# A change to a kernel

A Trainium2 kernel in raw Bass for eight cores. Each change is traced through the code before it is run; then its result is given, and at the end why.

## The inputs

From the reference program:

~~~python
kernel_name = 'mk_sandwich_d1_jaxref_r8_26dc1e'
~~~

The reference program's inputs, by name, type and shape, before any split over the cores:

~~~text
L0_attn_x: float32 [16, 512, 128]
L0_attn_Wq: float32 [128, 128]
L0_attn_Wk: float32 [128, 128]
L0_attn_Wv: float32 [128, 128]
L0_attn_lambda_params: float32 [4]
L0_attn_g1: float32 [128]
L0_attn_g2: float32 [8]
L0_attn_g3: float32 [128]
L0_attn_W1: float32 [128, 128]
L0_attn_W2: float32 [128, 128]
L0_ffn_w1_w: float32 [512, 128]
L0_ffn_w1_s: float32 [512]
L0_ffn_w2_w: float32 [512, 128]
L0_ffn_w2_s: float32 [512]
L0_ffn_h1_w: float32 [512, 512]
L0_ffn_h1_s: float32 [512]
L0_ffn_h2_w: float32 [512, 512]
L0_ffn_h2_s: float32 [512]
L0_ffn_w3_w: float32 [128, 512]
L0_ffn_w3_s: float32 [128]
~~~

## The kernel

This version passes the check below. Parts that the changes do not touch are left out, as marked.

~~~python
import concourse.bass as bass
from concourse import mybir
from contextlib import ExitStack
def layer_program(nc, x, wqk1, w23, rows, columns, f12_t, h1_t, h2_t, out):
    f32 = mybir.dt.float32
    f32r = mybir.dt.float32r
    ALU = mybir.AluOpType
    ACT = mybir.ActivationFunctionType
    X_AXIS = mybir.AxisListType.X
    TOKENS, E = x.shape
    PT = 128
    TILES = TOKENS // PT
    PAIR = 2
    PAIRS = TILES // PAIR
    PTOK = PAIR * PT
    H = 16
    HD = E // H
    HALF = HD // 2
    DH = h1_t.shape[1]
    NC = DH // PT
    QK = 2 * E
    KV = HD * HD
    KV_RING = 2
    MISC_BANKS = 2
    FFN_BANKS = 3
    W_RING = 4
    EPS = 2.0 ** -23
    LN_EPS = 1e-5
    LAMBDA_INIT = 0.2
    SCALE = (E // 2) ** -0.5
    EXP_AND_LN, GELU_AND_TANH = "natural_log_exp_and_others", "gelu_and_others"
# ... lines 32 to 34 left out
    with ctx:
        def sb(name, shape, dt=f32):
            return ctx.enter_context(nc.sbuf_tensor(name, shape, dt))
        def sem(name):
            return ctx.enter_context(nc.semaphore(name))
# ... lines 40 to 60 left out
        centre = sb("centre", [PT, PT])
        gained_centre = sb("gained_centre", [PT, PT])
        names = ("f12", "h1", "h2")
        w_cols = dict(f12=2 * DH, h1=NC * DH, h2=NC * DH)
        w_full = {n: sb(n + "_full", [PT, w_cols[n]]) for n in names}
        w_hi = {n: sb(n + "_hi", [PT, w_cols[n]], f32r) for n in names}
        w_dram = dict(f12=f12_t, h1=h1_t.rearrange("(k p) o -> p k o", p=PT),
                      h2=h2_t.rearrange("(k p) o -> p k o", p=PT))
        rest_sums = sb("rest_sums", [PT, len(names)])
        rest_sum = sb("rest_sum", [PT, 1])
        rest_total = sb("rest_total", [PT, 1])
        has_rests = sb("has_rests", [PT, 1], mybir.dt.int32)
        xs = sb("xs", [PT, TILES, E])
        norms = ("in", "attn", "mid", "ffn")
        in_parts = sb("in_parts", [PT, TILES, 6])
        in_stats = sb("in_stats", [PT, TILES, 2])
        ln_ss = {n: sb("squares_" + n, [PT, TILES]) for n in norms[1:]}
        ln_rstd = {n: sb("rstd_" + n, [PT, TILES]) for n in norms}
        ln_arg = {n: sb("arg_" + n, [PT, TILES]) for n in norms}
        minus_half = sb("minus_half", [PT, TILES])
        eps_col = sb("eps_col", [PT, 1])
        xn = sb("xn", [PT, TILES, E])
        exp_part = sb("exp_part", [PT, 2, PAIR, QK])
        qkv_sb = sb("qkv_sb", [PT, TILES, 3 * E])
        kv_sb = sb("kv_sb", [PT, TILES, KV])
        kv_prods = sb("kv_prods", [PT, KV_RING, KV * H])
        w_prods = sb("w_prods", [PT, W_RING, H * KV])
        attn_sq = sb("attn_sq", [PT, TILES, E])
        head_ss = sb("head_ss", [PT, TILES, H])
# ... lines 90 to 98 left out
        x1 = sb("x1", [PT, TILES, E])
        x_t = sb("x_t", [E, TOKENS])
        attn_3t = sb("attn_3t", [E, TOKENS])
        mlp_t = x_t
        xn2_hi = sb("xn2_hi", [E, TOKENS], f32r)
        xn2_lo = sb("xn2_lo", [E, TOKENS], f32r)
        layers = ("gate", "h1", "h2")
        act_full = {n: sb(n + "_act", [PT, 2, NC, PTOK]) for n in layers}
        act_hi = {n: sb(n + "_act_hi", [PT, 2, NC, PTOK], f32r) for n in layers[:2]}
        act_lo = {n: sb(n + "_act_lo", [PT, 2, NC, PTOK], f32r) for n in layers[:2]}
        qkv_ps = ctx.enter_context(nc.psum_tensor("qkv_ps", [PT, PAIR, 512], f32))
        attn_ps = ctx.enter_context(nc.psum_tensor("attn_ps", [PT, 512], f32))
        misc_ps = ctx.enter_context(nc.psum_tensor("misc_ps", [PT, MISC_BANKS, 512], f32))
        ffn_ps = ctx.enter_context(nc.psum_tensor("ffn_ps", [PT, FFN_BANKS, 512], f32))
        ffn_banks = [ffn_ps[:, b, :] for b in range(FFN_BANKS)] + [qkv_ps[:, b, :] for b in range(PAIR)]
        def each(name, n):
            return [sem(f"{name}_{i}") for i in range(n)]
        x_loaded = each("x_loaded", PAIRS)
        wqk1_loaded, w23_loaded = sem("wqk1_loaded"), sem("w23_loaded")
        rows_loaded, columns_loaded = sem("rows_loaded"), sem("columns_loaded")
        w_loaded = {n: sem(n + "_loaded") for n in names}
        out_stored = sem("out_stored")
        ident_step = sem("ident_step")
# ... lines 122 to 130 left out
        gained_centre_ready = sem("gained_centre_ready")
        projections_ps = sem("projections_ps")
        projections_ready = sem("projections_ready")
        w3_scaled = sem("w3_scaled")
        w23_sum_ready = sem("w23_sum_ready")
        w23_mean_ready = sem("w23_mean_ready")
        w23_ready = sem("w23_ready")
        w_hi_ready = {n: sem(n + "_hi_ready") for n in names}
        rest_sums_ready = sem("rest_sums_ready")
        rest_sum_ready = sem("rest_sum_ready")
        rest_total_ready = sem("rest_total_ready")
        flag_ready = sem("flag_ready")
        parts_ready = sem("parts_ready")
        stats_ready = {n: sem("stats_ready_" + n) for n in norms}
        arg_ready = {n: sem("arg_ready_" + n) for n in norms}
        small_ready = sem("small_ready")
        rstd_ready = {n: sem("rstd_ready_" + n) for n in norms}
        x_t_ps = sem("x_t_ps")
        x_t_ready = each("x_t_ready", PAIRS)
        qkv_ps_ready = sem("qkv_ps_ready")
# ... lines 151 to 158 left out
        attn_ready = sem("attn_ready")
        attn_sq_ready = sem("attn_sq_ready")
# ... lines 161 to 186 left out
        y_ps = sem("y_ps")
        out_ready = sem("out_ready")
        def tiles(p):
            return range(PAIR * p, PAIR * p + PAIR)
        def pair(p):
            return slice(PAIR * p, PAIR * p + PAIR)
        def columns_of(p):
            return slice(p * PTOK, (p + 1) * PTOK)
        def gate_uses(p):
            return [(what, p, j) for j in range(NC) for what in ("f1", "f2")]
        def hidden_uses(what, p):
            return [(what, p, j) for j in range(NC)]
        MISC_USES = [
            ("projections", 0), ("x_t", 0), ("x_t", 1), ("x_t", 2), ("x_t", 3), ("attn_3t", 0), ("mlp", 0),
            ("block", 0), ("attn_3t", 1), ("mlp", 1), ("block", 1), ("xn2_t", 0), ("attn_3t", 2), ("xn2_t", 1),
            ("mlp", 2), ("block", 2), ("attn_3t", 3), ("mlp", 3), ("xn2_t", 2), ("block", 3), ("xn2_t", 3), ("y", 0),
            ("y", 1), ("y", 2), ("y", 3), ("y_second", PAIRS - 1)]
        FFN_USES = [
            *gate_uses(0), ("f1", 1, 0), ("f2", 1, 0), ("f1", 1, 1), ("h1", 0, 0), ("f2", 1, 1), ("f1", 1, 2),
            ("f2", 1, 2), ("h1", 0, 1), ("h1", 0, 2), ("f1", 1, 3), ("h1", 0, 3), ("f2", 1, 3), ("h2", 0, 0),
            ("h1", 1, 0), ("f1", 2, 0), ("f2", 2, 0), ("f1", 2, 1), ("h2", 0, 1), ("f2", 2, 1), ("h1", 1, 1),
            ("f1", 2, 2), ("h1", 1, 2), ("f2", 2, 2), ("h1", 1, 3), ("f1", 2, 3), ("f2", 2, 3), ("h2", 0, 2),
            ("h2", 1, 0), ("h2", 0, 3), ("f1", 3, 0), ("h1", 2, 0), ("f2", 3, 0), ("f1", 3, 1), ("f2", 3, 1),
# ... lines 210 to 212 left out
            ("h2", 3, 3)]
        def misc_bank(what, p):
            return misc_ps[:, MISC_USES.index((what, p)) % MISC_BANKS, :]
        def y_bank(p, t):
            return misc_bank("y_second" if p == PAIRS - 1 and t % PAIR else "y", p)
        def ffn_bank(what, p, j):
            return ffn_banks[FFN_USES.index((what, p, j)) % len(ffn_banks)][:, :PTOK]
        def wait_misc_bank_read(pe, what, p):
            place = MISC_USES.index((what, p)) - MISC_BANKS
            if place >= 0:
                before, b = MISC_USES[place]
                if before in ("x_t", "attn_3t"):
                    pe.wait_ge(dict(x_t=x_t_ready, attn_3t=attn_3t_ready)[before][b], 1)
                else:
                    pe.wait_ge(dict(projections=projections_ready, mlp=mlp_ready, block=x1_ready, xn2_t=xn2_lo_ready,
                                    y=out_ready)[before], b + 1)
        def wait_ffn_bank_read(pe, what, p, j):
            place = FFN_USES.index((what, p, j)) - len(ffn_banks)
            if place >= 0:
                before, b, j_before = FFN_USES[place]
                reader = dict(f1=silu_ready, f2=full_ready["gate"], h1=full_ready["h1"], h2=full_ready["h2"])[before]
                pe.wait_ge(reader, NC * b + j_before + 1)
            elif place >= FFN_BANKS - len(ffn_banks):
                pe.wait_ge(qkv_ready, PAIRS)
        def take_projections(engine, copy):
            engine.wait_ge(projections_ps, 1)
            bank = misc_bank("projections", 0)
            copy(wqkv_centred[:, 0:QK], bank[:, 0:QK], (1.0 + EPS) ** -0.5)
            copy(wqkv_centred[:, QK:], bank[:, QK:3 * E], (1.0 + EPS) ** -0.5 * SCALE).then_inc(projections_ready, 1)
        def take_kv_products(engine, compute, t):
            p = t // PAIR
            engine.wait_ge(elu_ready, p + 1)
            if t >= KV_RING:
                engine.wait_ge(kv_ready, t - KV_RING + 1)
            k_ap = qkv_sb[:, t, E:QK].rearrange("p (e h) -> p e h", h=H)[:, None, :, :].broadcast_to([PT, HD, HD, H])
            v_ap = qkv_sb[:, t, QK:].rearrange("p (d h) -> p d h", h=H)[:, :, None, :].broadcast_to([PT, HD, HD, H])
            compute.tensor_tensor(kv_prods[:, t % KV_RING, :].rearrange("p (d e h) -> p d e h", d=HD, e=HD),
                                  k_ap, v_ap, ALU.mult).then_inc(kv_prods_ready[t], 1)
        def take_w_products(engine, compute, t):
            engine.wait_ge(kv_ready, t + 1)
            if t >= W_RING:
                engine.wait_ge(attn_ready, t - W_RING + 1)
            q_ap = qkv_sb[:, t, 0:E].rearrange("p (h e) -> p h e", e=HD)[:, :, None, :].broadcast_to([PT, H, HD, HD])
            kv_ap = kv_sb[:, t, :].rearrange("p (d e) -> p d e", d=HD)[:, None, :, :].broadcast_to([PT, H, HD, HD])
            compute.tensor_tensor(w_prods[:, t % W_RING, :].rearrange("p (h d e) -> p h d e", h=H, d=HD),
                                  q_ap, kv_ap, ALU.mult).then_inc(w_prods_ready[t], 1)
        def take_heads(engine, compute, p):
            engine.wait_ge(attn_gained, p + 1)
            engine.wait_ge(head_rstd_ready, p + 1)
            compute.tensor_tensor(attn_2[:, pair(p), :].rearrange("p t (h d) -> p t h d", d=HD),
                                  attn_u[:, pair(p), :].rearrange("p t (h d) -> p t h d", d=HD),
                                  head_rstd[:, pair(p), :, None].broadcast_to([PT, PAIR, H, HD]), ALU.mult
                                  ).then_inc(attn_2_ready[p], 1)
        def take_token_gains(engine, compute, p):
            engine.wait_ge(attn_2_ready[p], 1)
            engine.wait_ge(gains_ready, 2)
            compute.tensor_tensor(attn_2g[:, pair(p), :], attn_2[:, pair(p), :],
                                  token_gain[:, None, :].broadcast_to([PT, PAIR, E]), ALU.mult
                                  ).then_inc(attn_2g_ready[p], 1)
        def take_low(engine, compute, name, p, j):
            engine.wait_ge(hi_ready[name, p % 2][j], p // 2 + 1)
            compute.tensor_tensor(act_lo[name][:, p % 2, j, :], act_full[name][:, p % 2, j, :],
                                  act_hi[name][:, p % 2, j, :].bitcast(f32), ALU.subtract
                                  ).then_inc(lo_ready[name, p % 2][j], 1)
        def must_wait_sums(t, by_dve):
            return t > 0 and ((t - 1) in W_SUMS_ON_DVE) != by_dve
        attn_of_pair = attn_ps[:, 0:PTOK].rearrange("p (t e) -> p t e", e=E)
        def tile_of(bank, t):
            return bank[:, (t % PAIR) * E:(t % PAIR + 1) * E]
        W_SUMS_ON_DVE = (6, 7)
        W_SUMS_ON_PE = [t for t in range(TILES) if t not in W_SUMS_ON_DVE]
        block = ctx.enter_context(nc.Block())
        @block.sync
        def _(sp):
# ... lines 287 to 297 left out
            for p in range(PAIRS):
                sp.wait_ge(out_ready, p + 1)
                sp.dma_start(out_v[:, pair(p), :], x1[:, pair(p), :]).then_inc(out_stored, 16)
            sp.wait_ge(out_stored, 16 * PAIRS)
        @block.gpsimd
        def _(pool):
            def constants():
                nc.gpsimd.memset(ident[:, :], 0.0).then_inc(ident_step, 1)
                pool.wait_ge(ident_step, 1)
                nc.gpsimd.affine_select(out=ident[:, :], in_=ident[:, :], compare_op=ALU.not_equal, fill=1.0, base=0,
                                        pattern=[[-1, PT]], channel_multiplier=1).then_inc(ident_ready, 1)
                pool.wait_ge(ident_ready, 1)
                nc.gpsimd.tensor_scalar(centre[:, :], ident[:, :], -1.0 / E, None, ALU.add).then_inc(centre_ready, 1)
                nc.gpsimd.memset(minus_half[:, :], -0.5).then_inc(small_ready, 1)
                nc.gpsimd.memset(eps_col[:, :], EPS).then_inc(small_ready, 1)
                pool.wait_ge(small_ready, 2)
            def gains():
                pool.wait_ge(rows_loaded, 16)
                nc.gpsimd.tensor_scalar(head_gain[:, :].rearrange("p (h d) -> p h d", d=HD),
                                        g2_row[:, None, :].broadcast_to([PT, H, HD]),
                                        1.0 - LAMBDA_INIT, None, ALU.mult).then_inc(gains_ready, 1)
                nc.gpsimd.tensor_scalar(token_gain[:, :], g3_row, E ** 0.5, None, ALU.mult).then_inc(gains_ready, 1)
            def scales():
                pool.wait_ge(columns_loaded, 16)
                nc.gpsimd.tensor_scalar(half_f1_scale[:, :], f1_scale, 0.5, None, ALU.mult).then_inc(half_scale_ready, 1)
                pool.wait_ge(half_scale_ready, 1)
                nc.gpsimd.tensor_tensor(gate_scale[:, :], half_f1_scale[:, :], f2_scale, ALU.mult
                                        ).then_inc(scales_ready, 1)
            def rstd(name, p):
                pool.wait_ge(stats_ready[name], p + 1)
                eps = LN_EPS * EPS / (1.0 + EPS) if name == "in" else LN_EPS
                if name in ln_ss:
                    nc.gpsimd.tensor_scalar(ln_arg[name][:, pair(p)], ln_ss[name][:, pair(p)], 1.0 / E, eps,
                                            ALU.mult, ALU.add).then_inc(arg_ready[name], 1)
                else:
                    nc.gpsimd.tensor_scalar(ln_arg[name][:, pair(p)], in_stats[:, pair(p), 1], eps, None, ALU.add
                                            ).then_inc(arg_ready[name], 1)
                pool.wait_ge(arg_ready[name], p + 1)
                nc.gpsimd.tensor_tensor(ln_rstd[name][:, pair(p)], ln_arg[name][:, pair(p)], minus_half[:, pair(p)],
                                        ALU.pow).then_inc(rstd_ready[name], 1)
            def token_rstd(p):
                pool.wait_ge(tok_ss_ready, p + 1)
                nc.gpsimd.tensor_scalar(tok_arg[:, pair(p)], tok_ss[:, pair(p)], E * EPS, None, ALU.add
                                        ).then_inc(tok_arg_ready, 1)
                pool.wait_ge(tok_arg_ready, p + 1)
                nc.gpsimd.tensor_tensor(tok_rstd[:, pair(p)], tok_arg[:, pair(p)], minus_half[:, pair(p)], ALU.pow
                                        ).then_inc(tok_rstd_ready, 1)
            def lambda_identity():
                pool.wait_ge(lambda_ready, 1)
                nc.gpsimd.tensor_scalar(lam_ident[:, :], ident[:, :], minus_lambda, None, ALU.mult
                                        ).then_inc(lam_ident_ready, 1)
            def scale_w3():
                pool.wait_ge(w23_loaded, 16)
                nc.gpsimd.tensor_tensor(w23_sb[:, 1:, :], w23_sb[:, 1:, :],
                                        f3_scale_row[:, None, :].broadcast_to([PT, NC, E]), ALU.mult
                                        ).then_inc(w3_scaled, 1)
            def centre_w23():
                pool.wait_ge(w23_sum_ready, 1)
                nc.gpsimd.tensor_scalar(w23_mean[:, :], w23_sum[:, :], 1.0 / E, None, ALU.mult).then_inc(w23_mean_ready, 1)
                pool.wait_ge(w23_mean_ready, 1)
                nc.gpsimd.tensor_tensor(w23_centred[:, :, :], w23_sb[:, :, :],
                                        w23_mean[:, :, None].broadcast_to([PT, 1 + NC, E]), ALU.subtract
                                        ).then_inc(w23_ready, 1)
            def flag():
                pool.wait_ge(rest_sums_ready, len(names))
                nc.gpsimd.tensor_tensor(rest_sum[:, :], rest_sums[:, 0:1], rest_sums[:, 1:2], ALU.add
                                        ).then_inc(rest_sum_ready, 1)
                pool.wait_ge(rest_sum_ready, 1)
                nc.gpsimd.tensor_tensor(rest_sum[:, :], rest_sum[:, :], rest_sums[:, 2:3], ALU.add
                                        ).then_inc(rest_sum_ready, 1)
                pool.wait_ge(rest_sum_ready, 2)
                nc.gpsimd.partition_all_reduce(rest_total[:, :], rest_sum[:, :], PT, bass.bass_isa.ReduceOp.add
                                               ).then_inc(rest_total_ready, 1)
                pool.wait_ge(rest_total_ready, 1)
                nc.gpsimd.tensor_scalar(has_rests[:, :], rest_total[:, :], 0.0, None, ALU.is_gt).then_inc(flag_ready, 1)
            def kv_products(t):
                take_kv_products(pool, nc.gpsimd, t)
            def w_products(t):
                take_w_products(pool, nc.gpsimd, t)
            def heads(p):
                take_heads(pool, nc.gpsimd, p)
            def token_gains(p):
                take_token_gains(pool, nc.gpsimd, p)
            def low(name, p, j):
                take_low(pool, nc.gpsimd, name, p, j)
            constants(); gains(); rstd("in", 0); scale_w3(); rstd("in", 1); lambda_identity(); centre_w23()
            rstd("in", 2); scales(); kv_products(1); w_products(0); kv_products(3); rstd("in", 3); w_products(2)
            kv_products(5); flag(); token_gains(0); token_rstd(0); kv_products(6); w_products(5); token_gains(1)
            token_rstd(1); rstd("attn", 0); w_products(7); rstd("mid", 0); rstd("attn", 1); token_rstd(2)
            rstd("mid", 1); token_gains(3); token_rstd(3); low("gate", 0, 0); low("gate", 0, 1); low("gate", 0, 2)
            rstd("attn", 2); low("gate", 1, 0); rstd("mid", 2); low("h1", 0, 1); low("h1", 0, 2); low("gate", 1, 3)
            rstd("attn", 3); low("gate", 2, 0); rstd("mid", 3); low("h1", 1, 1); low("h1", 1, 2); low("gate", 2, 2)
            low("h1", 1, 3); low("gate", 2, 3); low("gate", 3, 0); rstd("ffn", 0); low("h1", 2, 1); low("h1", 2, 2)
            low("gate", 3, 1); rstd("ffn", 1); low("h1", 3, 0); low("h1", 3, 1); low("h1", 3, 2); low("h1", 3, 3)
            rstd("ffn", 2); rstd("ffn", 3)
        @block.scalar
        def _(act):
            def lambda_exp():
                act.wait_ge(lam_step, 1)
                nc.scalar.activation(lam_work[:, 2:4], lam_work[:, 0:2], ACT.Exp).then_inc(lam_exp, 1)
            def weights_high(k):
                n = names[k]
                act.wait_ge(w_loaded[n], 16)
                nc.scalar.activation(w_hi[n][:, :], w_full[n][:, :], ACT.Copy).then_inc(w_hi_ready[n], 1)
            def rests(k):
                n = names[k]
                low_halves = w_full[n][:, :].bitcast(mybir.dt.uint16)[:, 0::2]
                act.wait_ge(w_loaded[n], 16)
                if k > 0:
                    act.wait_ge(rest_sums_ready, k)
                nc.scalar.activation(act_full["h2"][:, :, :, :].rearrange("p i c s -> p (i c s)")[:, 0:w_cols[n]],
                                     low_halves, ACT.Copy, accum_out=rest_sums[:, k:k + 1]).then_inc(rest_sums_ready, 1)
            def copy_projections():
                take_projections(act, lambda to, ps, factor: nc.scalar.activation(to, ps, ACT.Copy, scale=factor))
            def copy_x_t(p):
                act.wait_ge(x_t_ps, p + 1)
                nc.scalar.activation(x_t[:, columns_of(p)], misc_bank("x_t", p)[:, 0:PTOK], ACT.Copy
                                     ).then_inc(x_t_ready[p], 1)
# ... lines 416 to 431 left out
            def squares(p):
                act.wait_ge(attn_ready, PAIR * p + PAIR)
                nc.scalar.activation(attn_sq[:, pair(p), :], attn_of_pair, ACT.Square).then_inc(attn_sq_ready, 1)
            def load_table(functions):
                nc.scalar.preload_act_table_set(functions)
            def head_rstd_of(p):
                if p == 0:
                    act.wait_ge(small_ready, 2)
                act.wait_ge(head_ss_ready, p + 1)
                nc.scalar.activation(head_ln[:, pair(p), :], head_ss[:, pair(p), :], ACT.Ln, bias=eps_col[:, 0:1],
                                     scale=1.0 / HD).then_inc(head_ln_ready, 1)
                act.wait_ge(head_ln_ready, p + 1)
                nc.scalar.activation(head_rstd[:, pair(p), :], head_ln[:, pair(p), :], ACT.Exp, scale=-0.5
                                     ).then_inc(head_rstd_ready, 1)
            def token_squares(p):
                act.wait_ge(attn_2_ready[p], 1)
                for t in tiles(p):
                    last = nc.scalar.activation(attn_u[:, t, :], attn_2[:, t, :], ACT.Square, accum_out=tok_ss[:, t:t + 1])
                last.then_inc(tok_ss_ready, 1)
            def copy_attn_3t(p):
                act.wait_ge(attn_3t_ps, p + 1)
                nc.scalar.activation(attn_3t[:, columns_of(p)], misc_bank("attn_3t", p)[:, 0:PTOK], ACT.Copy
                                     ).then_inc(attn_3t_ready[p], 1)
            def mlp_gelu(p):
                act.wait_ge(mlp_ps, p + 1)
                nc.scalar.activation(mlp_t[:, columns_of(p)], misc_bank("mlp", p)[:, 0:PTOK], ACT.Gelu
                                     ).then_inc(mlp_ready, 1)
            def xn2_high(p):
                act.wait_ge(xn2_t_ps, p + 1)
                nc.scalar.activation(xn2_hi[:, columns_of(p)], misc_bank("xn2_t", p)[:, 0:PTOK], ACT.Copy
                                     ).then_inc(xn2_hi_ready[p], 1)
            def block_squares(p):
                act.wait_ge(block_ps, p + 1)
                for t in tiles(p):
                    last = nc.scalar.activation(attn_sq[:, t, :], tile_of(misc_bank("block", p), t), ACT.Square,
                                                accum_out=ln_ss["attn"][:, t:t + 1])
                last.then_inc(stats_ready["attn"], 1)
# ... lines 469 to 488 left out
            def high(name, p, j):
                act.wait_ge(full_ready[name], NC * p + j + 1)
                nc.scalar.activation(act_hi[name][:, p % 2, j, :], act_full[name][:, p % 2, j, :], ACT.Copy
                                     ).then_inc(hi_ready[name, p % 2][j], 1)
# ... lines 493 to 522 left out
        def _(dve):
            def gain_centre():
                dve.wait_ge(centre_ready, 1)
                dve.wait_ge(columns_loaded, 16)
                nc.vector.tensor_scalar(gained_centre[:, :], centre[:, :], g1_col, None, ALU.mult
                                        ).then_inc(gained_centre_ready, 1)
            def copy_projections():
                take_projections(dve, lambda to, ps, factor: nc.vector.tensor_scalar(to, ps, factor, None, ALU.mult))
            def lambda_products():
                dve.wait_ge(rows_loaded, 16)
                nc.vector.tensor_tensor(lam_work[:, 0:2], lam_sb[:, 0:4:2], lam_sb[:, 1:4:2], ALU.mult
                                        ).then_inc(lam_step, 1)
# ... lines 535 to 541 left out
            def weights_high(k):
                n = names[k]
                dve.wait_ge(w_loaded[n], 16)
                nc.vector.tensor_copy(w_hi[n][:, :], w_full[n][:, :]).then_inc(w_hi_ready[n], 1)
            def copy_x_t(p):
                dve.wait_ge(x_t_ps, p + 1)
                nc.vector.tensor_copy(x_t[:, columns_of(p)], misc_bank("x_t", p)[:, 0:PTOK]).then_inc(x_t_ready[p], 1)
            def xn2_high(p):
                dve.wait_ge(xn2_t_ps, p + 1)
                nc.vector.tensor_copy(xn2_hi[:, columns_of(p)], misc_bank("xn2_t", p)[:, 0:PTOK]
                                      ).then_inc(xn2_hi_ready[p], 1)
            def copy_attn_3t(p):
                dve.wait_ge(attn_3t_ps, p + 1)
                nc.vector.tensor_copy(attn_3t[:, columns_of(p)], misc_bank("attn_3t", p)[:, 0:PTOK]
                                      ).then_inc(attn_3t_ready[p], 1)
            def w23_sum_of():
                dve.wait_ge(w3_scaled, 1)
                nc.vector.tensor_reduce(w23_sum[:, :], w23_sb[:, :, :], X_AXIS, ALU.add).then_inc(w23_sum_ready, 1)
            def statistics_in(p):
                dve.wait_ge(x_loaded[p], 16)
                for t in tiles(p):
                    last = nc.vector.bn_stats(in_parts[:, t, :], xs[:, t, :])
                last.then_inc(parts_ready, 1)
                dve.wait_ge(parts_ready, p + 1)
                for t in tiles(p):
                    last = nc.vector.bn_aggr(in_stats[:, t, :], in_parts[:, t, :])
                last.then_inc(stats_ready["in"], 1)
            def elu(p):
                dve.wait_ge(exp_ready, p + 1)
                qk = qkv_sb[:, pair(p), 0:QK]
                nc.vector.scalar_tensor_tensor(qk, exp_part[:, p % 2, :, :], -1.0, qk, ALU.add, ALU.max
                                               ).then_inc(elu_ready, 1)
            def kv_products(t):
                take_kv_products(dve, nc.vector, t)
            def kv_sums(t):
                dve.wait_ge(kv_prods_ready[t], 1)
                sums = nc.vector.tensor_reduce(kv_sb[:, t, :], kv_prods[:, t % KV_RING, :].rearrange("p (g h) -> p g h", h=H),
                                               X_AXIS, ALU.add)
                if t not in W_SUMS_ON_DVE:
                    sums.then_inc(kv_ready, 1)
                else:
                    sums.then_inc(kv_summed, 1)
                    dve.wait_ge(kv_summed, W_SUMS_ON_DVE.index(t) + 1)
                    dve.wait_ge(lambda_ready, 1)
                    half = kv_sb[:, t, :].rearrange("p (d e) -> p d e", e=HD)[:, :, HALF:]
                    nc.vector.tensor_scalar(half, half, minus_lambda, None, ALU.mult).then_inc(kv_ready, 1)
            def w_products(t):
                take_w_products(dve, nc.vector, t)
            def w_sums(t):
                if must_wait_sums(t, True):
                    dve.wait_ge(attn_ready, t)
                if t >= PAIR and t % PAIR == 0:
                    dve.wait_ge(attn_gained, t // PAIR)
                dve.wait_ge(w_prods_ready[t], 1)
                nc.vector.tensor_reduce(tile_of(attn_ps, t), w_prods[:, t % W_RING, :].rearrange("p (g e) -> p g e", e=HD),
                                        X_AXIS, ALU.add).then_inc(attn_ready, 1)
            def head_sums(p):
                dve.wait_ge(attn_sq_ready, p + 1)
                nc.vector.tensor_reduce(head_ss[:, pair(p), :],
                                        attn_sq[:, pair(p), :].rearrange("p t (h d) -> p t h d", d=HD), X_AXIS, ALU.add
                                        ).then_inc(head_ss_ready, 1)
            def gain_heads(p):
                if p == 0:
                    dve.wait_ge(gains_ready, 2)
                dve.wait_ge(attn_sq_ready, p + 1)
                nc.vector.tensor_tensor(attn_u[:, pair(p), :], attn_of_pair,
                                        head_gain[:, None, :].broadcast_to([PT, PAIR, E]), ALU.mult
                                        ).then_inc(attn_gained, 1)
            def heads(p):
                take_heads(dve, nc.vector, p)
            def token_gains(p):
                take_token_gains(dve, nc.vector, p)
            def tokens(p):
                dve.wait_ge(tok_rstd_ready, p + 1)
                dve.wait_ge(attn_2g_ready[p], 1)
                for t in tiles(p):
                    last = nc.vector.scalar_tensor_tensor(attn_3[:, t, :], attn_2g[:, t, :], tok_rstd[:, t:t + 1],
                                                          attn_2[:, t, :], ALU.mult, ALU.add)
                last.then_inc(attn_3_ready, 1)
            def block_residual(p):
                dve.wait_ge(rstd_ready["attn"], p + 1)
                bank = misc_bank("block", p)
                for t in tiles(p):
                    last = nc.vector.scalar_tensor_tensor(x1[:, t, :], tile_of(bank, t),
                                                          ln_rstd["attn"][:, t:t + 1], xs[:, t, :], ALU.mult, ALU.add)
                last.then_inc(x1_ready, 1)
            def normalise_mid(p):
                dve.wait_ge(rstd_ready["mid"], p + 1)
                for t in tiles(p):
                    last = nc.vector.tensor_scalar(xn[:, t, :], x1[:, t, :], in_stats[:, t, 0:1],
                                                   ln_rstd["mid"][:, t:t + 1], ALU.subtract, ALU.mult)
                last.then_inc(xn2_ready, 1)
            def xn2_low(p):
                dve.wait_ge(xn2_hi_ready[p], 1)
                nc.vector.tensor_tensor(xn2_lo[:, columns_of(p)], misc_bank("xn2_t", p)[:, 0:PTOK],
                                        xn2_hi[:, columns_of(p)].bitcast(f32), ALU.subtract).then_inc(xn2_lo_ready, 1)
            def silu(p, j):
                dve.wait_ge(tanh_ready, NC * p + j + 1)
                chunk = act_full["gate"][:, p % 2, j, :]
                nc.vector.scalar_tensor_tensor(chunk, chunk, 1.0, ffn_bank("f1", p, j), ALU.add, ALU.mult
                                               ).then_inc(silu_ready, 1)
# ... lines 643 to 648 left out
            def high(name, p, j):
                dve.wait_ge(full_ready[name], NC * p + j + 1)
                nc.vector.tensor_copy(act_hi[name][:, p % 2, j, :], act_full[name][:, p % 2, j, :]
                                      ).then_inc(hi_ready[name, p % 2][j], 1)
            def low(name, p, j):
                take_low(dve, nc.vector, name, p, j)
            def final(p):
                dve.wait_ge(rstd_ready["ffn"], p + 1)
                for t in tiles(p):
                    last = nc.vector.scalar_tensor_tensor(x1[:, t, :], tile_of(y_bank(p, t), t),
                                                          ln_rstd["ffn"][:, t:t + 1], x1[:, t, :], ALU.mult, ALU.add)
                last.then_inc(out_ready, 1)
            gain_centre(); statistics_in(0); lambda_products(); statistics_in(1); lambda_sum(); copy_x_t(0)
            copy_x_t(1); w23_sum_of(); statistics_in(2); weights_high(0); statistics_in(3); copy_x_t(3); elu(0)
            kv_products(0); kv_sums(0); kv_sums(1); elu(1); w_products(1); kv_products(2); kv_sums(2); elu(2)
            kv_sums(3); kv_products(4); head_sums(0); gain_heads(0); w_products(3); heads(0); kv_sums(4); elu(3)
            kv_sums(5); tokens(0); head_sums(1); gain_heads(1); w_products(4); kv_sums(6); heads(1); w_products(6)
            kv_products(7); tokens(1); kv_sums(7); block_residual(0); gain_heads(2); head_sums(2); w_sums(6)
            w_sums(7); normalise_mid(0); heads(2); head_sums(3); xn2_high(0); block_residual(1); xn2_low(0)
            gain_heads(3); token_gains(2); heads(3); tokens(2); normalise_mid(1); copy_attn_3t(2); silu(0, 0)
            gate(0, 0); silu(0, 1); xn2_low(1); silu(0, 2); gate(0, 1); gate(0, 2); silu(0, 3); high("gate", 0, 2)
            gate(0, 3); tokens(3); silu(1, 0); low("gate", 0, 3); gate(1, 0); silu(1, 1); block_residual(2)
            silu(1, 2); gate(1, 1); gate(1, 2); high("gate", 1, 1); high("h1", 0, 0); low("gate", 1, 1)
            low("gate", 1, 2); normalise_mid(2); low("h1", 0, 0); high("h1", 0, 2); silu(1, 3); gate(1, 3); xn2_low(2)
            low("h1", 0, 3); silu(2, 0); gate(2, 0); block_residual(3); high("gate", 2, 0); silu(2, 1)
            low("h1", 1, 0); gate(2, 1); high("gate", 2, 1); low("gate", 2, 1); normalise_mid(3); silu(2, 2)
# ... lines 675 to 678 left out
            high("h1", 3, 2); high("h1", 3, 3); final(2); final(3)
        @block.tensor
        def _(pe):
            pe.wait_ge(ident_ready, 1)
            def keep_clock(times):
                for _ in range(times):
                    nc.tensor.matmul(ffn_ps[:, FFN_BANKS - 1, 0:PT], ident[:, :], ident[:, :], start=True, stop=True)
            def transposes(bank, source, p):
                for t in tiles(p):
                    last = nc.tensor.transpose(bank[:, (t % PAIR) * PT:(t % PAIR + 1) * PT], source[:, t, :], ident[:, :])
                return last
            def centre_projections():
                wait_misc_bank_read(pe, "projections", 0)
                pe.wait_ge(wqk1_loaded, 16)
                pe.wait_ge(gained_centre_ready, 1)
                nc.tensor.matmul(misc_bank("projections", 0)[:, 0:3 * E], gained_centre[:, :], wqkv, start=True, stop=True
                                 ).then_inc(projections_ps, 1)
            def transpose_x(p):
                wait_misc_bank_read(pe, "x_t", p)
                pe.wait_ge(x_loaded[p], 16)
                transposes(misc_bank("x_t", p), xs, p).then_inc(x_t_ps, 1)
            def qkv(p):
                if p == 0:
                    pe.wait_ge(projections_ready, 1)
                else:
                    pe.wait_ge(qkv_ready, p)
                pe.wait_ge(x_t_ready[p], 1)
                for t in tiles(p):
                    last = nc.tensor.matmul(qkv_ps[:, t % PAIR, 0:3 * E], x_t[:, t * PT:(t + 1) * PT], wqkv_centred[:, :],
                                            start=True, stop=True)
                last.then_inc(qkv_ps_ready, 1)
            def w_sums(t):
                if t == W_SUMS_ON_PE[0]:
                    pe.wait_ge(lam_ident_ready, 1)
                if must_wait_sums(t, False):
                    pe.wait_ge(attn_ready, t)
                if t >= PAIR and t % PAIR == 0:
                    pe.wait_ge(attn_gained, t // PAIR)
                pe.wait_ge(w_prods_ready[t], 1)
                parts = w_prods[:, t % W_RING, :].rearrange("p (g e) -> p e g", e=HD)
                for e in range(HD):
                    last = nc.tensor.matmul(tile_of(attn_ps, t), (ident if e < HALF else lam_ident)[:, :], parts[:, e, :],
                                            start=(e == 0), stop=(e == HD - 1))
                last.then_inc(attn_ready, 1)
            def transpose_attn_3(p):
                wait_misc_bank_read(pe, "attn_3t", p)
                pe.wait_ge(attn_3_ready, p + 1)
                transposes(misc_bank("attn_3t", p), attn_3, p).then_inc(attn_3t_ps, 1)
            def mlp_up(p):
                wait_misc_bank_read(pe, "mlp", p)
                pe.wait_ge(attn_3t_ready[p], 1)
                nc.tensor.matmul(misc_bank("mlp", p)[:, 0:PTOK], w1, attn_3t[:, columns_of(p)], start=True, stop=True
                                 ).then_inc(mlp_ps, 1)
            def mlp_down(p):
                wait_misc_bank_read(pe, "block", p)
                if p == 0:
                    pe.wait_ge(centre_ready, 1)
                    pe.wait_ge(w23_ready, 1)
                pe.wait_ge(mlp_ready, p + 1)
                for t in tiles(p):
                    to = tile_of(misc_bank("block", p), t)
                    token = slice(t * PT, (t + 1) * PT)
                    nc.tensor.matmul(to, attn_3t[:, token], centre[:, :], start=True, stop=False)
                    last = nc.tensor.matmul(to, mlp_t[:, token], w23_centred[:, 0, :], start=False, stop=True)
                last.then_inc(block_ps, 1)
            def transpose_xn2(p):
                wait_misc_bank_read(pe, "xn2_t", p)
                pe.wait_ge(xn2_ready, p + 1)
                transposes(misc_bank("xn2_t", p), xn, p).then_inc(xn2_t_ps, 1)
            def up_chunk(what, p, j, exact):
                wait_ffn_bank_read(pe, what, p, j)
# ... lines 750 to 761 left out
            def gate_chunks(p, exact):
                for j in range(NC):
                    up_chunk("f1", p, j, exact)
                    up_chunk("f2", p, j, exact)
# ... lines 766 to 786 left out
            def hidden_start(what, p, exact):
                hidden_parts(what, p, 0, range(NC // 2), exact)
            def hidden_chunk(what, p, j, exact):
                hidden_parts(what, p, j, range(NC // 2 if j == 0 else 0, NC), exact)
            def hidden_chunks(what, p, exact):
                for j in range(NC):
                    hidden_chunk(what, p, j, exact)
            def down_parts(p, t, sources):
                to, token = tile_of(y_bank(p, t), t), slice((t % PAIR) * PT, (t % PAIR + 1) * PT)
                for k in sources:
                    pe.wait_ge(full_ready["h2"], NC * p + k + 1)
                    last = nc.tensor.matmul(to, act_full["h2"][:, p % 2, k, token], w23_centred[:, 1 + k, :],
                                            start=(k == 0), stop=(k == NC - 1))
                return last
            def tiles_started(p):
                return tiles(p) if p == PAIRS - 1 else tiles(p)[:1]
# ... lines 803 to 805 left out
                    wait_misc_bank_read(pe, "y_second", p)
                for t in tiles_started(p):
                    down_parts(p, t, range(NC - 1))
            def down(p):
                for t in tiles(p):
                    last = down_parts(p, t, range(NC - 1 if t in tiles_started(p) else 0, NC))
                last.then_inc(y_ps, 1)
            keep_clock(5); centre_projections(); transpose_x(0); keep_clock(1); transpose_x(1); qkv(0); transpose_x(2)
            transpose_x(3); keep_clock(2); qkv(1); keep_clock(4); qkv(2); keep_clock(10); qkv(3); w_sums(0); w_sums(1)
            keep_clock(9); w_sums(2); w_sums(3); keep_clock(4); transpose_attn_3(0); keep_clock(4); mlp_up(0)
            w_sums(4); mlp_down(0); w_sums(5); keep_clock(1); transpose_attn_3(1); keep_clock(1); mlp_up(1)
            keep_clock(1); mlp_down(1); keep_clock(7); transpose_xn2(0)
            def with_ffn(exact):
                keep_clock(6); up_chunk("f1", 0, 0, exact); keep_clock(2); up_chunk("f2", 0, 0, exact)
                transpose_attn_3(2); up_chunk("f1", 0, 1, exact); up_chunk("f2", 0, 1, exact); transpose_xn2(1)
                up_chunk("f1", 0, 2, exact); mlp_up(2); up_chunk("f2", 0, 2, exact); up_chunk("f1", 0, 3, exact)
                up_chunk("f2", 0, 3, exact); mlp_down(2); up_chunk("f1", 1, 0, exact); up_chunk("f2", 1, 0, exact)
                up_chunk("f1", 1, 1, exact); hidden_start("h1", 0, exact); up_chunk("f2", 1, 1, exact)
                transpose_attn_3(3); up_chunk("f1", 1, 2, exact); hidden_chunk("h1", 0, 0, exact)
                up_chunk("f2", 1, 2, exact); hidden_chunk("h1", 0, 1, exact); mlp_up(3)
                hidden_chunk("h1", 0, 2, exact); up_chunk("f1", 1, 3, exact); hidden_chunk("h1", 0, 3, exact)
                up_chunk("f2", 1, 3, exact); transpose_xn2(2); hidden_start("h2", 0, exact); mlp_down(3)
                hidden_start("h1", 1, exact); up_chunk("f1", 2, 0, exact); hidden_chunk("h2", 0, 0, exact)
                up_chunk("f2", 2, 0, exact); hidden_chunk("h1", 1, 0, exact); up_chunk("f1", 2, 1, exact)
                hidden_chunk("h2", 0, 1, exact); up_chunk("f2", 2, 1, exact); hidden_chunk("h1", 1, 1, exact)
                up_chunk("f1", 2, 2, exact); hidden_chunk("h1", 1, 2, exact); up_chunk("f2", 2, 2, exact)
                hidden_chunk("h1", 1, 3, exact); up_chunk("f1", 2, 3, exact); transpose_xn2(3)
                up_chunk("f2", 2, 3, exact); hidden_chunk("h2", 0, 2, exact); hidden_start("h2", 1, exact)
                hidden_chunk("h2", 0, 3, exact); up_chunk("f1", 3, 0, exact); hidden_start("h1", 2, exact)
                up_chunk("f2", 3, 0, exact); hidden_chunk("h2", 1, 0, exact); hidden_chunk("h1", 2, 0, exact)
                down_start(0); up_chunk("f1", 3, 1, exact); down(0); up_chunk("f2", 3, 1, exact)
                hidden_chunk("h1", 2, 1, exact); up_chunk("f1", 3, 2, exact); hidden_chunk("h1", 2, 2, exact)
                up_chunk("f2", 3, 2, exact); hidden_chunk("h1", 2, 3, exact); hidden_chunk("h2", 1, 1, exact)
                up_chunk("f1", 3, 3, exact); hidden_chunk("h2", 1, 2, exact); up_chunk("f2", 3, 3, exact)
                hidden_chunk("h2", 1, 3, exact); down_start(1); hidden_start("h1", 3, exact); down(1)
                hidden_chunk("h1", 3, 0, exact); hidden_start("h2", 2, exact); hidden_chunk("h1", 3, 1, exact)
                hidden_chunk("h2", 2, 0, exact); hidden_chunk("h1", 3, 2, exact); hidden_chunk("h2", 2, 1, exact)
                hidden_chunk("h1", 3, 3, exact); hidden_chunk("h2", 2, 2, exact); hidden_start("h2", 3, exact)
                hidden_chunk("h2", 2, 3, exact); down_start(2); hidden_chunk("h2", 3, 0, exact); down(2)
                hidden_chunk("h2", 3, 1, exact); hidden_chunk("h2", 3, 2, exact); hidden_chunk("h2", 3, 3, exact)
                down_start(3); down(3)
            pe.wait_ge(flag_ready, 1)
            rests = pe.value_load(has_rests[0:1, 0:1], min_val=0, max_val=1)
            with pe.If(rests == 0):
# ... lines 850 to 852 left out
def kernel(**inputs):
# ... lines 854 to 857 left out
    cores, heads, dim = 8, 16, 8
    a = {k.removeprefix("L0_"): np.asarray(v) for k, v in inputs.items()}
    def by_component(w):
        return w.reshape(heads, dim, -1).transpose(1, 0, 2).reshape(heads * dim, -1)
# ... lines 862 to 875 left out
    args = [nc.dram_tensor(name, v.shape, mb.dt.from_np(v.dtype), kind="ExternalInput").ap()
            for name, v in feeds[0].items()]
    args.append(nc.dram_tensor("out", shares.shape[1:], mb.dt.from_np(np.dtype("float32")), kind="ExternalOutput").ap())
# ... lines 879 to 882 left out
~~~

## The check

Each version is built for the chip and then run in the instruction-level simulator with its race detector on. The run must end, and the outputs must be finite and agree with the reference within bounds. A version can fail by a data race, a semaphore race, a deadlock, NaN or inf, wrong values, a read of memory that it has not written, or a refusal by the build. The simulator fills memory that was never written with NaN and refuses most reads of bytes that still belong to an earlier tile.

## Change 1, to the kernel above

~~~diff
--- before.py
+++ after.py
@@ -67,9 +67,8 @@
         w_dram = dict(f12=f12_t, h1=h1_t.rearrange("(k p) o -> p k o", p=PT),
                       h2=h2_t.rearrange("(k p) o -> p k o", p=PT))
         rest_sums = sb("rest_sums", [PT, len(names)])
-        rest_sum = sb("rest_sum", [PT, 1])
-        rest_total = sb("rest_total", [PT, 1])
-        has_rests = sb("has_rests", [PT, 1], mybir.dt.int32)
+        ones_col = sb("ones_col", [PT, 1])
+        has_rests = sb("has_rests", [1, 1], mybir.dt.int32)
         xs = sb("xs", [PT, TILES, E])
         norms = ("in", "attn", "mid", "ffn")
         in_parts = sb("in_parts", [PT, TILES, 6])
@@ -109,6 +108,7 @@
         qkv_ps = ctx.enter_context(nc.psum_tensor("qkv_ps", [PT, PAIR, 512], f32))
         attn_ps = ctx.enter_context(nc.psum_tensor("attn_ps", [PT, 512], f32))
         misc_ps = ctx.enter_context(nc.psum_tensor("misc_ps", [PT, MISC_BANKS, 512], f32))
+        rest_total = attn_ps[0:1, 2 * PTOK - 1:2 * PTOK]
         ffn_ps = ctx.enter_context(nc.psum_tensor("ffn_ps", [PT, FFN_BANKS, 512], f32))
         ffn_banks = [ffn_ps[:, b, :] for b in range(FFN_BANKS)] + [qkv_ps[:, b, :] for b in range(PAIR)]
         def each(name, n):
@@ -137,8 +137,7 @@
         w23_ready = sem("w23_ready")
         w_hi_ready = {n: sem(n + "_hi_ready") for n in names}
         rest_sums_ready = sem("rest_sums_ready")
-        rest_sum_ready = sem("rest_sum_ready")
-        rest_total_ready = sem("rest_total_ready")
+        rest_total_ps = sem("rest_total_ps")
         flag_ready = sem("flag_ready")
         parts_ready = sem("parts_ready")
         stats_ready = {n: sem("stats_ready_" + n) for n in norms}
@@ -252,9 +251,9 @@
             engine.wait_ge(kv_ready, t + 1)
             if t >= W_RING:
                 engine.wait_ge(attn_ready, t - W_RING + 1)
-            q_ap = qkv_sb[:, t, 0:E].rearrange("p (h e) -> p h e", e=HD)[:, :, None, :].broadcast_to([PT, H, HD, HD])
-            kv_ap = kv_sb[:, t, :].rearrange("p (d e) -> p d e", d=HD)[:, None, :, :].broadcast_to([PT, H, HD, HD])
-            compute.tensor_tensor(w_prods[:, t % W_RING, :].rearrange("p (h d e) -> p h d e", h=H, d=HD),
+            q_ap = qkv_sb[:, t, 0:E].rearrange("p (h e) -> p e h", e=HD)[:, :, :, None].broadcast_to([PT, HD, H, HD])
+            kv_ap = kv_sb[:, t, :].rearrange("p (d e) -> p e d", d=HD)[:, :, None, :].broadcast_to([PT, HD, H, HD])
+            compute.tensor_tensor(w_prods[:, t % W_RING, :].rearrange("p (e h d) -> p e h d", e=HD, h=H),
                                   q_ap, kv_ap, ALU.mult).then_inc(w_prods_ready[t], 1)
         def take_heads(engine, compute, p):
             engine.wait_ge(attn_gained, p + 1)
@@ -310,7 +309,8 @@
                 nc.gpsimd.tensor_scalar(centre[:, :], ident[:, :], -1.0 / E, None, ALU.add).then_inc(centre_ready, 1)
                 nc.gpsimd.memset(minus_half[:, :], -0.5).then_inc(small_ready, 1)
                 nc.gpsimd.memset(eps_col[:, :], EPS).then_inc(small_ready, 1)
-                pool.wait_ge(small_ready, 2)
+                nc.gpsimd.memset(ones_col[:, :], 1.0).then_inc(small_ready, 1)
+                pool.wait_ge(small_ready, 3)
             def gains():
                 pool.wait_ge(rows_loaded, 16)
                 nc.gpsimd.tensor_scalar(head_gain[:, :].rearrange("p (h d) -> p h d", d=HD),
@@ -358,18 +358,6 @@
                 nc.gpsimd.tensor_tensor(w23_centred[:, :, :], w23_sb[:, :, :],
                                         w23_mean[:, :, None].broadcast_to([PT, 1 + NC, E]), ALU.subtract
                                         ).then_inc(w23_ready, 1)
-            def flag():
-                pool.wait_ge(rest_sums_ready, len(names))
-                nc.gpsimd.tensor_tensor(rest_sum[:, :], rest_sums[:, 0:1], rest_sums[:, 1:2], ALU.add
-                                        ).then_inc(rest_sum_ready, 1)
-                pool.wait_ge(rest_sum_ready, 1)
-                nc.gpsimd.tensor_tensor(rest_sum[:, :], rest_sum[:, :], rest_sums[:, 2:3], ALU.add
-                                        ).then_inc(rest_sum_ready, 1)
-                pool.wait_ge(rest_sum_ready, 2)
-                nc.gpsimd.partition_all_reduce(rest_total[:, :], rest_sum[:, :], PT, bass.bass_isa.ReduceOp.add
-                                               ).then_inc(rest_total_ready, 1)
-                pool.wait_ge(rest_total_ready, 1)
-                nc.gpsimd.tensor_scalar(has_rests[:, :], rest_total[:, :], 0.0, None, ALU.is_gt).then_inc(flag_ready, 1)
             def kv_products(t):
                 take_kv_products(pool, nc.gpsimd, t)
             def w_products(t):
@@ -382,7 +370,7 @@
                 take_low(pool, nc.gpsimd, name, p, j)
             constants(); gains(); rstd("in", 0); scale_w3(); rstd("in", 1); lambda_identity(); centre_w23()
             rstd("in", 2); scales(); kv_products(1); w_products(0); kv_products(3); rstd("in", 3); w_products(2)
-            kv_products(5); flag(); token_gains(0); token_rstd(0); kv_products(6); w_products(5); token_gains(1)
+            kv_products(5); token_gains(0); token_rstd(0); kv_products(6); w_products(5); token_gains(1)
             token_rstd(1); rstd("attn", 0); w_products(7); rstd("mid", 0); rstd("attn", 1); token_rstd(2)
             rstd("mid", 1); token_gains(3); token_rstd(3); low("gate", 0, 0); low("gate", 0, 1); low("gate", 0, 2)
             rstd("attn", 2); low("gate", 1, 0); rstd("mid", 2); low("h1", 0, 1); low("h1", 0, 2); low("gate", 1, 3)
@@ -587,13 +575,16 @@
                     nc.vector.tensor_scalar(half, half, minus_lambda, None, ALU.mult).then_inc(kv_ready, 1)
             def w_products(t):
                 take_w_products(dve, nc.vector, t)
+            def flag():
+                dve.wait_ge(rest_total_ps, 1)
+                nc.vector.tensor_scalar(has_rests[:, :], rest_total, 0.0, None, ALU.is_gt).then_inc(flag_ready, 1)
             def w_sums(t):
                 if must_wait_sums(t, True):
                     dve.wait_ge(attn_ready, t)
                 if t >= PAIR and t % PAIR == 0:
                     dve.wait_ge(attn_gained, t // PAIR)
                 dve.wait_ge(w_prods_ready[t], 1)
-                nc.vector.tensor_reduce(tile_of(attn_ps, t), w_prods[:, t % W_RING, :].rearrange("p (g e) -> p g e", e=HD),
+                nc.vector.tensor_reduce(tile_of(attn_ps, t), w_prods[:, t % W_RING, :].rearrange("p (e g) -> p g e", e=HD),
                                         X_AXIS, ALU.add).then_inc(attn_ready, 1)
             def head_sums(p):
                 dve.wait_ge(attn_sq_ready, p + 1)
@@ -662,7 +653,7 @@
             copy_x_t(1); w23_sum_of(); statistics_in(2); weights_high(0); statistics_in(3); copy_x_t(3); elu(0)
             kv_products(0); kv_sums(0); kv_sums(1); elu(1); w_products(1); kv_products(2); kv_sums(2); elu(2)
             kv_sums(3); kv_products(4); head_sums(0); gain_heads(0); w_products(3); heads(0); kv_sums(4); elu(3)
-            kv_sums(5); tokens(0); head_sums(1); gain_heads(1); w_products(4); kv_sums(6); heads(1); w_products(6)
+            kv_sums(5); flag(); tokens(0); head_sums(1); gain_heads(1); w_products(4); kv_sums(6); heads(1); w_products(6)
             kv_products(7); tokens(1); kv_sums(7); block_residual(0); gain_heads(2); head_sums(2); w_sums(6)
             w_sums(7); normalise_mid(0); heads(2); head_sums(3); xn2_high(0); block_residual(1); xn2_low(0)
             gain_heads(3); token_gains(2); heads(3); tokens(2); normalise_mid(1); copy_attn_3t(2); silu(0, 0)
@@ -715,11 +706,18 @@
                 if t >= PAIR and t % PAIR == 0:
                     pe.wait_ge(attn_gained, t // PAIR)
                 pe.wait_ge(w_prods_ready[t], 1)
-                parts = w_prods[:, t % W_RING, :].rearrange("p (g e) -> p e g", e=HD)
+                parts = w_prods[:, t % W_RING, :].rearrange("p (e g) -> p e g", e=HD)
                 for e in range(HD):
                     last = nc.tensor.matmul(tile_of(attn_ps, t), (ident if e < HALF else lam_ident)[:, :], parts[:, e, :],
                                             start=(e == 0), stop=(e == HD - 1))
                 last.then_inc(attn_ready, 1)
+            def total_rests():
+                pe.wait_ge(small_ready, 3)
+                for k in range(len(names)):
+                    pe.wait_ge(rest_sums_ready, k + 1)
+                    last = nc.tensor.matmul(rest_total, ones_col[:, :], rest_sums[:, k:k + 1], start=(k == 0),
+                                            stop=(k == len(names) - 1))
+                last.then_inc(rest_total_ps, 1)
             def transpose_attn_3(p):
                 wait_misc_bank_read(pe, "attn_3t", p)
                 pe.wait_ge(attn_3_ready, p + 1)
@@ -812,7 +810,7 @@
                 last.then_inc(y_ps, 1)
             keep_clock(5); centre_projections(); transpose_x(0); keep_clock(1); transpose_x(1); qkv(0); transpose_x(2)
             transpose_x(3); keep_clock(2); qkv(1); keep_clock(4); qkv(2); keep_clock(10); qkv(3); w_sums(0); w_sums(1)
-            keep_clock(9); w_sums(2); w_sums(3); keep_clock(4); transpose_attn_3(0); keep_clock(4); mlp_up(0)
+            total_rests(); keep_clock(9); w_sums(2); w_sums(3); keep_clock(4); transpose_attn_3(0); keep_clock(4); mlp_up(0)
             w_sums(4); mlp_down(0); w_sums(5); keep_clock(1); transpose_attn_3(1); keep_clock(1); mlp_up(1)
             keep_clock(1); mlp_down(1); keep_clock(7); transpose_xn2(0)
             def with_ffn(exact):
~~~

### Trace

1. The diff, in order.
 - `rest_sum` and the SBUF `rest_total` go; `ones_col` [128,1] arrives; `has_rests` shrinks to [1,1] int32.
 - `rest_total` becomes `attn_ps[0:1, 511:512]`, since PTOK = 256.
 - Semaphores: `rest_sum_ready` and the old `rest_total_ready` go, `rest_total_ps` arrives.
 - `take_w_products` writes `w_prods` as (e h d) instead of (h d e).
 - `constants` adds a memset of `ones_col`; `small_ready` now ends at 3.
 - Pool `flag` is removed; a DVE `flag` is added after `kv_sums(5)`.
 - DVE and PE `w_sums` read `w_prods` as (e g).
 - PE `total_rests` is added after `w_sums(1)`.

2. Does the new product layout agree with both readers? HD = 8, H = 16, KV = 64, so a slot holds 1024 values. The writer puts (e,h,d) at e·128 + h·8 + d. `q_ap` has shape [128,8,16,8] with d broadcast, and `kv_ap` has the same shape with h broadcast. Element (e,h,d) is q[h,e]·kv[d,e], the old product. PE reads `parts[:, e, :]`, g = h·8 + d, a contiguous run at e·128. DVE views (p g e) and reduces over e. `tile_of` receives 128 columns as before. For e < 4 PE uses `ident`, for e ≥ 4 `lam_ident`; DVE tiles 6 and 7 have the upper e half of `kv_sb` scaled. Trips t = 0, t = 3 and t = 7 use slots 0, 3 and 3, and t = 7 waits for `attn_ready` 4. Values and slot reuse close.

3. Are the new operands legal? The matmul has stationary `ones_col` [128,1] and moving `rest_sums[:, k:k+1]` [128,1], giving [1,1] fp32 in PSUM at partition 0. TensorE writes PSUM, so that is allowed. DVE reads one PSUM element and writes int32 into SBUF; one PSUM tensor input is allowed. `value_load(has_rests[0:1, 0:1])` stays inside [1,1]. SBUF growth is nil. This closes.

4. Are the inputs written first? `ones_col` is the third `small_ready` increment, and PE waits for 3. Each `rest_sums` column is written by ACT `rests(k)`, with `rest_sums_ready` at k+1, and PE waits for k+1 before matmul k. ACT `head_rstd_of(0)` waits for `small_ready` 2, needing `eps_col`, the second memset. Could memset three's increment stand in for memset two's? Both are Pool instructions on one queue, each core takes them in order, and an instruction completes only when all eight cores are done, so the third cannot finish before the second. This closes.

5. Is the sum itself right? k = 0 starts and clears the bits of the bank over quadrant 0; k = 1 and k = 2 accumulate at column 511. Tiles 0 and 1, in columns 0:256, have finished their groups, and clearing bits leaves data alone. `w_sums(2)` later uses `start=True` at columns 0:128, again clearing bits only, so column 511 keeps its value for `flag`. Bytes and accumulation close.

6. Can the new PE wait hang? PE now stops before `w_sums(2)` until `rest_sums_ready` is 3. If ACT placed `rests(2)` after `squares(1)`, which waits for `attn_ready` 4, there would be a cycle. The ACT call order is among the left-out lines, so this stays undecided and is not guessed at. DVE `flag` comes after `gain_heads(0)`, and `total_rests` needs nothing from DVE beyond earlier steps on the printed lines. `attn_gained` 1 for `w_sums(2)` comes before `flag` on DVE, so no cycle is seen there.

7. Who else uses bank `attn_ps` while `total_rests` writes it? `w_sums(1)` ends with `last.then_inc(attn_ready, 1)`, taking it to 2. ACT `squares(0)` waits for exactly that, `act.wait_ge(attn_ready, PAIR * p + PAIR)`, and reads `attn_of_pair`, columns 0:256 on all partitions. `total_rests` follows on PE with waits on `small_ready` and `rest_sums_ready` only. If the `rests` calls precede `squares(0)` on ACT, nothing places the PE writes before or after that read.

8. Would a late `rests(2)`, issued after `squares(0)`, save it? Then the last PE write comes once `rest_sums_ready` is 3, but DVE `gain_heads(0)` waits only for `gains_ready` 2 and `attn_sq_ready` 1 and reads the same columns. The barrier `pe.wait_ge(attn_gained, t // PAIR)` belongs to `w_sums(2)`, after `total_rests`. `rest_total_ps` is waited on by `flag`, which follows `gain_heads(0)`. So the PE write and the `gain_heads(0)` read are unordered under either placement, unless ACT makes all its `rests` calls behind a wait that follows `gain_heads(0)`, as the one for `attn_2_ready[0]` does.

9. Do disjoint columns excuse it? Column 511 against 0:256 shares no byte. The Trainium skill's PSUM page says two engines on one bank and 32-partition quadrant at once collide, even at disjoint columns, and that guards go by bank. Partition 0 is in quadrant 0 of both accesses. The other uses of this bank obey that: `gain_heads` waits for `attn_sq_ready` rather than sharing the read with ACT, and `must_wait_sums` orders PE against DVE writers.

10. Is the read side ordered? `flag` waits for `rest_total_ps` 1 and reads the bank on DVE. PE meanwhile continues to `w_sums(2)`, released by `attn_gained` 1 and `w_prods_ready[2]`, and to `w_sums(3)`, released by `w_products(3)`, both before `flag` in DVE order. Nothing makes either finish before `flag` reads. `squares(1)` on ACT, after `attn_ready` 4, is also unordered with `flag`. `w_sums(4)` is safe, as it waits for `attn_gained` 2, which DVE gives after `flag`. This is a second unordered bank sharing.

11. Weighing. Layout, values, operands and first writes hold. The earliest fault is `total_rests` writing `attn_ps` beside `squares(0)` or `gain_heads(0)`, then `flag` reading beside `w_sums(2)`, `w_sums(3)` or `squares(1)`. The missing order is likely from the printed lines, though the ACT order is left out; actual overlap depends on timing. A hang through the unseen ACT order is only possible. The forecast is a PSUM bank conflict, reported as a data race; a pass would need the accesses to be judged by bytes or to miss each other in time.

Verdict before the run: it fails with a data race (chance of passing: 30 in 100).

### Result

The version failed with a data race.

~~~text
PsumBankConflict: PSUM bank conflict (core 0): Activation READ(attn_ps) and the earlier PE WRITE(attn_ps) both use PSUM bank 2, partitions 0-31, and nothing orders them: the earlier instruction is PE instruction #58 and engine Activation is only synchronized with PE instructions through #55.
Prior Instruction I-975 :  PE Matmult wait:S[rest_sums_ready]>=3 out=[dt.float32@attn_ps_set+511:[[512, 1], [1, 1]]] in=[dt.float32@rest_sums_set+2:[[3, 128], [1, 1]], dt.float32@ones_col_set:[[1, 128], [1, 1]]] start_tensor_calc=False stop_tensor_calc=True tile_size=(128, 32) tile_position=(0, 0)  update:S[rest_total_ps]++1
Current Instruction I-302 : ACT Activation wait:S[attn_ready]>=2 out=[dt.float32@attn_sq_set:[[1024, 128], [1, 256]]] in=[dt.float32@attn_ps_set:[[512, 128], [1, 256]], 0, 1, 0] func=ActivationFunctionType.Square  update:S[attn_sq_ready]++1
~~~

## Trying a fix

Steps 7 and 8 found it: PE #58 is the k = 2 matmul of `total_rests`, #55 ends `w_sums(1)`, and Activation's read is `squares(0)`. Step 10's `flag` reads share the fault. `rest_total` needs a bank idle until `flag_ready`: `ffn_ps` bank 0; `keep_clock` writes bank 2.

~~~diff
--- before.py
+++ after.py
@@ -109,6 +109,6 @@
         attn_ps = ctx.enter_context(nc.psum_tensor("attn_ps", [PT, 512], f32))
         misc_ps = ctx.enter_context(nc.psum_tensor("misc_ps", [PT, MISC_BANKS, 512], f32))
-        rest_total = attn_ps[0:1, 2 * PTOK - 1:2 * PTOK]
         ffn_ps = ctx.enter_context(nc.psum_tensor("ffn_ps", [PT, FFN_BANKS, 512], f32))
+        rest_total = ffn_ps[0:1, 0, 0:1]
         ffn_banks = [ffn_ps[:, b, :] for b in range(FFN_BANKS)] + [qkv_ps[:, b, :] for b in range(PAIR)]
         def each(name, n):
~~~

No printed access touches `ffn_ps` bank 0 before `with_ffn`. `flag` reads after `rest_total_ps` 1, and PE waits for `flag_ready` 1 before its FFN matmuls. That orders the write, the read and the reuse, with no new bank or wait. Left-out early uses of the bank, or a fault behind the first, such as `small_ready` reaching 3 beside ACT's wait for 2, remain small risks. Chance of passing: 88 in 100.

The patched version passed the check.

The pass bears out the cause, and the patch cures it: PE writes, `flag` reads, and `pe.wait_ge(flag_ready, 1)` then holds PE back from the FFN, though no chip ran it. No order is added and none of the change is given up. The place is not in `FFN_USES`, so `wait_ffn_bank_read` does not guard it. The move also takes step 10's pairs out of a shared bank; they were not tested alone.

## Why change 1 failed

The deciding rule is on the Trainium skill's PSUM page: two engines on one bank and 32-partition quadrant collide even at disjoint columns, so order is owed by bank and quadrant. Before the change Pool formed the sum in SBUF, and the sum used no PSUM bank. A chip is exposed too: by that page, overlapping accesses raise `PSUM_COLLISION`, and the read mostly returns wrong data. Whether these accesses overlap in time was not measured.

The trace in hindsight. The forecast was right, by the real cause. Steps 7 and 9 decided it: an unordered write and read in one bank and quadrant, where order is owed by bank and quadrant and not by byte.

Step 11 says a pass could come if the accesses "miss each other in time"; the message's ground is that "nothing orders them", so missing order is what it reports.

Steps 6 to 8 left the ACT order open. The message settles part of it: the matmul that waited for `rest_sums_ready` 3 came before the Square, so `rests(2)` precedes `squares(0)` on ACT. The hang suspected in step 6, from `rests(2)` behind `squares(1)`, is therefore excluded.

The second sharing, in step 10, is not named by the message, and the printed lines do not prove it unordered. Before `flag`, DVE runs `heads(0)` and `elu(3)`, which wait for ACT through `head_rstd_ready` 1 and `exp_ready` 4. If the left-out ACT order put `squares(1)`, which waits for `attn_ready` 4, ahead of either signal, `flag` would follow `w_sums(2)`, `w_sums(3)` and `squares(1)`. Step 10's "Nothing makes either finish before `flag` reads" therefore claims more than the printed lines show, as does the try's sentence that its reads share the fault. The patched version has no such sharing in either case, since `flag` reads a bank of `ffn_ps` while `w_sums(2)`, `w_sums(3)` and `squares(1)` stay in `attn_ps`.

To carry over. When a small result is placed in unused columns of a PSUM bank already in use, check that its write and its read are ordered against every other engine's access to that bank and 32-partition quadrant, not only against those touching the same bytes.
